# A change to a kernel

A Trainium2 kernel in Tile for eight cores. Each change is traced through the code before it is run; then its result is given, and at the end why.

## The inputs

From the reference program:

~~~python
kernel_name = 'mk_seq_preln_d2_jaxref_r8_e3ba84'
~~~

The reference program's inputs, by name, type and shape, before any split over the cores:

~~~text
L0_attn_x: bfloat16 [16, 512, 128]
L0_attn_Wq: bfloat16 [128, 128]
L0_attn_bq: bfloat16 [128]
L0_attn_Wk: bfloat16 [128, 128]
L0_attn_bk: bfloat16 [128]
L0_attn_Wv: bfloat16 [128, 128]
L0_attn_bv: bfloat16 [128]
L0_attn_Wo: bfloat16 [128, 128]
L0_attn_bo: bfloat16 [128]
L0_attn_m: bfloat16 [16]
L0_ffn_gate_w: bfloat16 [8, 128]
L0_ffn_gate_bias: bfloat16 [8]
L0_ffn_w1: bfloat16 [8, 128, 128]
L0_ffn_w3: bfloat16 [8, 128, 128]
L0_ffn_w2: bfloat16 [8, 128, 128]
L0_ffn_sw1: bfloat16 [256, 128]
L0_ffn_sw3: bfloat16 [256, 128]
L0_ffn_sw2: bfloat16 [128, 256]
L1_attn_Wq: bfloat16 [128, 128]
L1_attn_Wk: bfloat16 [128, 128]
L1_attn_Wv: bfloat16 [128, 128]
L1_attn_Wo: bfloat16 [128, 128]
L1_ffn_norm_weight: bfloat16 [128]
L1_ffn_router_weight: bfloat16 [16, 128]
L1_ffn_router_bias: bfloat16 [16]
L1_ffn_fc1_weight: bfloat16 [16, 512, 128]
L1_ffn_fc1_bias: bfloat16 [16, 512]
L1_ffn_fc2_weight: bfloat16 [16, 128, 512]
L1_ffn_fc2_bias: bfloat16 [16, 128]
~~~

## The kernel

This version passes the check below. Parts that the changes do not touch are left out, as marked.

~~~python
import math
import concourse.bass as bass
import concourse.tile as tile
from concourse import mybir
from concourse.libnrt import PhysicalAddress, get_dma_mask_from_physical, logical_to_physical_core_id
F32 = mybir.dt.float32
BF = mybir.dt.bfloat16
AF = mybir.ActivationFunctionType
ALU = mybir.AluOpType
AX = mybir.AxisListType
GROUPS = [list(range(8))]
NT = 8
# ... lines 13 to 17 left out
def kernel(tc, ins, outs):
    nc = tc.nc
    out = outs[0]
    V, S, G, T = nc.vector, nc.scalar, nc.gpsimd, nc.tensor
    import contextlib
    with contextlib.ExitStack() as st:
        cst = st.enter_context(tc.sbuf_pool(name="cst", bufs=1))
# ... lines 25 to 28 left out
        psO = st.enter_context(tc.psum_pool(name="psO", bufs=2))
        def po(dt=F32):
            return psO.tile([128, 512] if dt == F32 else [128, 1024], dt, name="po")
        def pa():
            return psA.tile([128, 2, 512], F32, name="pa")
        def pb(dt=F32, shape=None):
            t = psB.tile([128, 512] if dt == F32 else [128, 1024], dt, name="pb")
            return t
        xb = cst.tile([128, NT, 128], BF, name="xb")
# ... lines 38 to 51 left out
        m16 = cst.tile([16, 1], BF, name="m16")
        nc.sync.dma_start(out=m16[:], in_=ins["L0_attn_m"][:].unsqueeze(1))
        boB = cst.tile([128, 128], BF, name="boB")
# ... lines 55 to 61 stand in the diff
        nc.sync.dma_start(out=w2n[:, 0:2, :], in_=ins["L0_ffn_sw2"][:, :].rearrange("d (e i) -> d e i", i=128))
        nc.sync.dma_start(out=w1n[:, 2:10, :], in_=ins["L0_ffn_w1"][:, :, :].rearrange("e i d -> i e d"))
        nc.sync.dma_start(out=w3n[:, 2:10, :], in_=ins["L0_ffn_w3"][:, :, :].rearrange("e i d -> i e d"))
# ... lines 65 to 88 left out
        onesf = cst.tile([128, 128], F32, name="onesf")
        G.memset(onesf[:], 1.0)
        e16a = cst.tile([16, 16, 8], F32, name="e16a")
        G.affine_select(out=e16a[:], in_=onesf[0:16, :].rearrange("p (a b) -> p a b", a=16), pattern=[[-1, 16], [0, 8]], compare_op=ALU.is_equal, fill=0.0, base=0, channel_multiplier=1)
# ... lines 93 to 97 left out
        G.affine_select(out=identf[:], in_=onesf[:], pattern=[[-1, 128]], compare_op=ALU.is_equal, fill=0.0, base=0, channel_multiplier=1)
# ... lines 99 to 102 left out
        va = cst.tile([128, NT, 16, 9], BF, name="va")
        def consts2():
# ... lines 105 to 112 left out
            bmp = pb()
# ... lines 114 to 122 left out
            V.tensor_reduce(out=q4[:], in_=identf[:].rearrange("p (c j) -> p j c", j=4), axis=AX.X, op=ALU.add)
            scp = pb()
# ... lines 125 to 134 left out
        def ln_parts(y, x, a, b, on_act=False, pool=False, lag=False):
# ... lines 136 to 142 left out
            V.tensor_scalar(rs[:], mv[:, :, 1], a, b, ALU.mult, ALU.add)
            if lag:
                yield
            if on_act:
                S.activation(rs[:], rs[:], AF.Ln)
                S.activation(rs[:], rs[:], AF.Exp, scale=-0.5)
# ... lines 149 to 157 left out
        def tr_psum(srcs, wide=False):
            p = psA.tile([128, 2048], BF, name="pa") if wide else pb(BF)
            for i, s in enumerate(srcs):
                T.transpose(out=p[:, i * 128:(i + 1) * 128], in_=s, identity=ident[:])
            return p[:, 0:len(srcs) * 128].rearrange("p (n f) -> p n f", n=len(srcs))
        def weave(*gens):
            gens = list(gens)
            while gens:
                gens = [g for g in gens if next(g, "end") != "end"]
# ... lines 167 to 182 left out
        f1T = cst.tile([128, 64, 128], BF, name="f1T", tag="f1T")
# ... lines 184 to 191 left out
        def expert_weights(lo, hi, on_act, wide=False):
            for c in range(lo, hi):
                for fn, fT in zip(fns.pop(c), (f1T, f2T)):
                    p = psA.tile([128, 2048], BF, name="pa") if wide == "both" or (wide and fT is f1T) else pb(BF)
# ... lines 196 to 199 left out
                    src = p[:, 0:1024].rearrange("p (n f) -> p n f", n=8)
                    if on_act:
                        S.copy(out=fT[:, 8 * c:8 * c + 8, :], in_=src)
                    else:
                        V.tensor_copy(fT[:, 8 * c:8 * c + 8, :], src)
# ... lines 205 to 209 left out
        y0 = cst.tile([128, NT, 128], BF, name="y0", tag="y0")
        y0T = cst.tile([128, NT, 128], BF, name="y0T", tag="y0T")
        qk = cst.tile([128, NT, 256], BF, name="qk", tag="qk")
        qkv = cst.tile([128, NT, 384], BF, name="qkv", tag="qkv")
        qT = cst.tile([128, NT, 128], BF, name="qT", tag="qT")
        x1 = cst.tile([128, NT, 128], F32, name="x1", tag="x1")
        man = {mybir.EngineType.PE, mybir.EngineType.Activation, mybir.EngineType.DVE, mybir.EngineType.Pool}
        def residual():
            G.tensor_tensor(out=x1[:], in0=xb[:], in1=boB[:].unsqueeze(1).to_broadcast([128, NT, 128]), op=ALU.add)
            yield
        def lin_attn(s):
            sl = slice(4 * s, 4 * s + 4)
            S.copy(out=y0T[:, sl, :], in_=tr_psum([y0[:, 4 * s + t, :] for t in range(4)]))
            yield
            ss = wk.tile([128, 128], F32, name="ss", bufs=2)
            for tp in (2 * s, 2 * s + 1):
# ... lines 226 to 229 left out
                (V.tensor_copy if tp == 2 else S.copy)(out=qkv[:, 2 * tp:2 * tp + 2, :], in_=p[:, :, 0:384])
                sq = wk.tile([128, 2, 256], F32, name="sq", tag="f2k")
                src = qkv[:, 2 * tp:2 * tp + 2, 0:256]
                if tp == 1:
                    G.tensor_tensor(out=sq[:], in0=src, in1=src, op=ALU.mult)
                else:
                    S.activation(sq[:], src, AF.Square)
                V.tensor_reduce(out=ss[:, (tp % 2) * 64:(tp % 2) * 64 + 64], in_=sq[:].rearrange("p t (h d) -> p (t h) d", d=8), axis=AX.X, op=ALU.add)
# ... lines 238 to 242 left out
            S.activation(rn[:], ss[:], AF.Exp, scale=-0.5)
# ... lines 244 to 249 left out
            p = po()
# ... lines 251 to 254 left out
            S.copy(out=qT[:, sl, :], in_=tr_psum([qk[:, 4 * s + t, 0:128] for t in range(4)]))
            yield
            p2 = po()
# ... lines 258 to 261 left out
            p3 = po()
            for t in range(4):
                T.matmul(p3[:, t * 128:(t + 1) * 128], lhsT=qT[:, 4 * s + t, :], rhs=mm[:], start=True, stop=True)
            V.tensor_tensor(out=x1[:, sl, :], in0=p3[:].rearrange("p (t d) -> p t d", t=4), in1=x1[:, sl, :], op=ALU.add)
            yield
        s16 = cst.tile([16, 1], F32, name="s16")
        def head_scale():
            G.tensor_scalar(s16[:], m16[:], -80.0, None, ALU.max)
            S.activation(s16[:], s16[:], AF.Exp, scale=-1.0)
            yield
            V.tensor_scalar(s16[:], s16[:], 1.0, None, ALU.add)
            V.reciprocal(s16[:], s16[:])
            S.activation(s16[:], s16[:], AF.Exp, scale=-math.log(512.0))
            yield
        with tc.manual_schedule(engines=man):
            warm = po()
            for _ in range(12):
                T.matmul(warm[:], lhsT=z128[:, 0:128], rhs=z128[:], start=True, stop=True)
            weave(*[ln_parts(y0[:, 4 * s:4 * s + 4, :], xb[:, 4 * s:4 * s + 4, :], 1.0, 1e-5, True) for s in range(2)], head_scale())
# ... lines 281 to 285 left out
        y1 = cst.tile([128, NT, 128], F32, name="y1", tag="y1")
        y1Tl = cst.tile([128, NT, 128], BF, name="y1Tl", tag="y1Tf")
# ... lines 288 to 294 stand in the diff
        rw4 = cst.tile([128, 2, 48], BF, name="rw4")
        ebase = cst.tile([128, 1], F32, name="ebase")
        def gate_w():
# ... lines 298 to 300 left out
            gwp = pb(BF)
# ... lines 302 to 304 left out
        def gate_front(s):
            sl = slice(4 * s, 4 * s + 4)
            yield from ln_parts(y1[:, sl, :], x1[:, sl, :], 1.0, 1e-5, True, True)
            if s == 0:
                gps.append(po())
            gp = gps[0]
            p = pb()
            for t in range(4):
                T.transpose(out=p[:, t * 128:(t + 1) * 128], in_=y1[:, 4 * s + t, :], identity=identf[:])
            S.copy(out=y1T[:, sl, :], in_=p[:].rearrange("p (t d) -> p t d", t=4))
# ... lines 315 to 320 left out
        def gate_back():
            gp = gps[0]
            gl = wk.tile([128, NT, 8], F32, name="gl")
            g1 = wk.tile([128, NT], F32, name="g1")
            gpv = gp[:, 0:64].rearrange("p (t e) -> p t e", e=8)
            bc = lambda a: a[:].unsqueeze(2).to_broadcast([128, NT, 8])
# ... lines 327 to 331 left out
            g2 = wk.tile([128, NT], F32, name="g2")
            V.tensor_reduce(out=g2[:], in_=gl[:], axis=AX.X, op=ALU.add)
            V.reciprocal(g2[:], g2[:])
            V.tensor_tensor(out=gl[:], in0=gl[:], in1=bc(g2), op=ALU.mult)
            sb = wk.tile([128, NT, 8], F32, name="sb")
            V.tensor_tensor(out=sb[:], in0=gl[:], in1=gbias[:].unsqueeze(1).to_broadcast([128, NT, 8]), op=ALU.add)
            V.tensor_reduce(out=g1[:], in_=sb[:], axis=AX.X, op=ALU.max)
            eq = wk.tile([128, NT, 8], F32, name="eq")
            V.tensor_tensor(out=eq[:], in0=sb[:], in1=bc(g1), op=ALU.is_ge)
            V.scalar_tensor_tensor(out=eq[:], in0=eq[:], scalar=-1e30, in1=sb[:], op0=ALU.mult, op1=ALU.add)
# ... lines 342 to 345 left out
            gtp = pb(BF)
# ... lines 347 to 356 left out
        def moe0():
            accs, yvs, hs = [], [], {}
            for s in range(2):
                yvs.append(y1T[:, 4 * s:4 * s + 4, :].rearrange("p t f -> p (t f)"))
            def second(s, e):
                h = hs.pop((s, e))
                for t in range(4):
                    T.matmul(accs[s][:, t * 128:(t + 1) * 128], lhsT=h[:, t * 128:(t + 1) * 128], rhs=w2T[:, e, :], start=(e == 0 and t == 0), stop=(e == 9), skip_group_check=True)
                if e == 9:
                    sl = slice(4 * s, 4 * s + 4)
                    V.tensor_tensor(out=x2[:, sl, :], in0=accs[s][:].rearrange("p (t d) -> p t d", t=4), in1=x1[:, sl, :], op=ALU.add)
# ... lines 368 to 370 left out
            def bcast(n):
                p = pb()
# ... lines 373 to 386 left out
            def front(n):
                s, e = units[n]
                if 9 <= n < 14 and n % 3 == 0:
                    a, b = pb(), pb()
# ... lines 391 to 397 left out
                if n > 7 and n % 2:
                    bs = wk.tile([128, 512], BF, name="bs")
                    S.copy(out=bs[:], in_=b[:])
# ... lines 401 to 410 left out
            accs.extend([po(), po()])
# ... lines 412 to 418 left out
            second(*units[0])
# ... lines 420 to 423 left out
            second(*units[1])
# ... lines 425 to 427 left out
            for n in range(4, 20):
# ... lines 429 to 436 left out
                second(*units[n - 2])
                yield units[n]
            second(*units[-2])
            second(*units[-1])
# ... lines 441 to 448 stand in the diff
        def attn_in(s, gap=0):
            sl = slice(4 * s, 4 * s + 4)
            cp = S.copy if s == 0 else V.tensor_copy
            for _ in ln_parts(y2[:, sl, :], x2[:, sl, :], 1.0, 1e-5):
                yield
                yield from idle(gap)
            cp(out=y2T[:, s, :].rearrange("d (p t) -> d t p", t=4), in_=tr_psum([y2[:, 4 * s + t, :] for t in range(4)]))
            yield
            yield from idle(gap)
            p = pb()
            T.matmul(p[:], lhsT=waT[:, 1, :], rhs=y2T[:, s, :], start=True, stop=True)
            cp(out=k1T[:, s, :], in_=p[:])
            p = pb()
            T.matmul(p[:], lhsT=waT[:, 0, :], rhs=y2T[:, s, :], start=True, stop=True)
            cp(out=q1T[:, s, :], in_=p[:])
            yield
            p = pb()
            for t in range(4):
                T.matmul(p[:, t * 128:(t + 1) * 128], lhsT=y2T[:, s, t * 128:(t + 1) * 128], rhs=waT[:, 2, :], start=True, stop=True)
            cp(out=va[:, sl, :, 0:8], in_=p[:].rearrange("p (t h d) -> p t h d", t=4, d=8))
            yield
        def head_keys(s, r):
            km = wk.tile([128, 4, 512], BF, name="km", bufs=2)
            for j in range(4):
                V.tensor_scalar(km[:, j, :], k1T[:, s, :], m16s[s][:, 4 * r + j:4 * r + j + 1], None, ALU.mult)
            return km
        def smm(dst, km, s, j, kt):
            T.matmul(dst, lhsT=km[:, j, kt * 128:(kt + 1) * 128], rhs=q1T[:, s, kt * 128:512], start=True, stop=True)
        def causal(dg, n):
            G.affine_select(out=dg, in_=dg, pattern=([[0, n]] if n > 1 else []) + [[1, 128]], compare_op=ALU.is_ge, fill=0.0, base=0, channel_multiplier=-1)
        def score_unit(s, r, j, km, grp):
            p = pa()
            if j < 4:
# ... lines 482 to 485 left out
                S.activation(pt[:], p[:].rearrange("p a b -> p (a b)"), AF.Exp, scale=isc)
# ... lines 487 to 492 left out
                grp.append(pt)
            else:
# ... lines 495 to 497 left out
                S.activation(pk[:].rearrange("p j c -> p (j c)"), p[:].rearrange("p a b -> p (a b)"), AF.Exp, scale=isc)
                causal(pk[:, :, 0:128], 4)
                grp.append(pk)
# ... lines 501 to 511 left out
        def bound(s):
            q2 = []
            for i, src in enumerate((k1T, q1T)):
                q2.append(wk.tile([128, 512], BF, name="q2", tag="xg", bufs=4))
                (G if s else V).tensor_tensor(out=q2[i][:], in0=src[:, s, :], in1=src[:, s, :], op=ALU.mult)
# ... lines 517 to 520 left out
            for i in range(2):
                p = pb()
# ... lines 523 to 530 left out
        def bound_flag():
            okm = wk.tile([128, 1], BF, name="okm")
            V.tensor_tensor(out=okm[:], in0=okp[:, 0:1], in1=okp[:, 1:2], op=ALU.mult)
            p = pb()
            T.matmul(p[0:1, 0:1], lhsT=okm[:], rhs=ones[:, 0:1], start=True, stop=True)
            V.tensor_scalar(flA[:], p[0:1, 0:1], 127.5, None, ALU.is_lt)
            yield
        o1s = [cst.tile([128, 4, 16, 8], BF, name="o1%d" % s) for s in range(2)]
        def norm(s, oa, lo, hi):
            n = hi - lo
            pvs = []
            for i in range(2):
                pv = oa[i][:, 0:288].rearrange("p (q h d) -> p q h d", q=2, d=9)[:, :, lo:hi, :]
                rc = wk.tile([128, 2, 16], F32, name="rc")
                V.reciprocal(rc[:, :, 0:n], pv[:, :, :, 8])
                pvs.append((pv, rc))
            for i, (pv, rc) in enumerate(pvs):
                V.tensor_tensor(out=o1s[s][:, 2 * i:2 * i + 2, lo:hi, :], in0=pv[:, :, :, 0:8], in1=rc[:, :, 0:n].unsqueeze(3).to_broadcast([128, 2, n, 8]), op=ALU.mult)
# ... lines 549 to 637 left out
        def route_logits(s):
            if s:
                p = pb(BF)
# ... lines 641 to 645 left out
            else:
                V.tensor_copy(xnT[:, 0:4, :], tr_psum([xn[:, t, :] for t in range(4)]))
            yield
            sl = slice(4 * s, 4 * s + 4)
            p = pb()
# ... lines 651 to 653 left out
            (S.copy if s else V.tensor_copy)(out=lg[:, :, sl], in_=p[:, 0:64].rearrange("p (t e) -> p e t", t=4))
            if s:
                yield
        def softmax_weights(s):
            sl = slice(4 * s, 4 * s + 4)
            lb = wk.tile([128, 4, 16], F32, name="lb")
            V.tensor_tensor(out=lb[:], in0=lg[:, :, sl].rearrange("p e t -> p t e"), in1=rbias[:].unsqueeze(1).to_broadcast([128, 4, 16]), op=ALU.add)
# ... lines 661 to 674 left out
        def slots(s, gap=0):
            sl = slice(4 * s, 4 * s + 4)
            lt = po() if s else pb()
# ... lines 678 to 704 left out
            p = (po if s else pb)(BF)
# ... lines 706 to 710 left out
            p = po() if s else pb()
# ... lines 712 to 715 left out
            for i in range(2):
                V.scalar_tensor_tensor(out=pv_[:, i, :, :], in0=p[:, 32 * i:32 * i + 32].rearrange("p (h e) -> p h e", h=2), scalar=1.0,
                                       in1=sl_[:, i, :].rearrange("p (h e) -> p h e", h=2), op0=ALU.add, op1=ALU.mult)
            yield
        def one_hot_rows(s):
            sl = slice(4 * s, 4 * s + 4)
            for t in range(4 * s, 4 * s + 4):
                V.tensor_tensor(out=OH[:, t, :, :, :], in0=pos[:, t, :].rearrange("p (g j) -> p g j", j=4).unsqueeze(2).to_broadcast([128, 4, C, 4]),
                                in1=iota1[:].unsqueeze(1).to_broadcast([128, 4, C, 4]), op=ALU.is_equal)
                yield
            V.scalar_tensor_tensor(out=pos[:, sl, :], in0=pos[:, sl, :], scalar=float(C), in1=pos[:, sl, :], op0=ALU.is_le, op1=ALU.mult)
        def oh(t, g):
            return OH[:, t, g, :, :].rearrange("p c j -> p (c j)")
        def gathers(s):
            for q in (2 * s, 2 * s + 1):
                p = pa()[:, 0, :]
                for i in range(2):
                    T.matmul(p[:], lhsT=xn[:, 2 * q + i, :], rhs=OH[:, 2 * q + i, :, :, :].rearrange("p g c j -> p (g c j)"), start=(i == 0), stop=(i == 1))
# ... lines 734 to 746 stand in the diff
        def wa_weights():
            S.copy(out=waT[:], in_=tr_psum([wan[:, i, :] for i in range(4)]))
# ... lines 749 to 752 left out
        with tc.manual_schedule(engines=man):
            rcg = router_consts()
            ew = chain(expert_weights(0, 1, True, True), expert_weights(1, 2, True))
            def steps_(*gs):
                for g in gs:
                    next(g, None)
                    yield
            weave(chain(lin_attn(0), gate_front(0)), chain(lin_attn(1), gate_front(1)), chain(residual(), late_consts()), chain(idle(2), lw, gate_w(), wa_weights()), chain(idle(8), steps_(ew, ew)),
                  chain(idle(5), steps_(rcg), idle(1), steps_(rcg, rcg, rcg, rcg)))
            gb = gate_back()
            next(gb)
            next(rcg, None)
            m = moe0()
            for _ in range(2):
                next(ew)
            next(m)
            next(rcg, None)
            for _ in range(2):
                next(ew)
            weave(gb)
            next(rcg, None)
            next(m)
            weave(rcg, ew)
            fill = expert_weights(2, 7, False)
            side, bd = attn_in(0), bound(0)
            for s, e in m:
                if s == 1 and e in (4, 6, 7, 8):
                    next(side)
                if (s, e) == (1, 8):
                    next(bd)
                if e == -1:
                    S.preload_act_table_set(LNEXP)
                    weave(bd)
                    kms[(0, 0)] = head_keys(0, 0)
            weave(side)
            weave(steps_(fill, fill))
        oas = [None, None]
        with tc.manual_schedule(engines=man2):
# ... lines 791 to 794 left out
            def do_pv():
                s, r, j = queue.pop(0)[1]
                if r == 0 and j == 0:
                    oas[s] = [po(), po()]
# ... lines 799 to 807 left out
            for n, (s, r, j) in enumerate(units):
# ... lines 809 to 816 left out
                if j < 4:
                    queue.append((n + (5 if (s, r) == (1, 0) and j == 0 else 2 if r == 3 else 3), (s, r, j)))
                for _ in range(2 if len(queue) > 4 else 1):
                    if queue and queue[0][0] <= n and do_pv():
                        side = chain(side, after(0), slots(0, 3), one_hot_rows(0), softmax_weights(0))
                if n == 39:
                    norm(1, oas[1], 0, 12)
                next(side, None)
                if n >= 15:
                    next(fill, None)
            while queue:
                do_pv()
                next(side, None)
            norm(1, oas[1], 12, 16)
            weave(side, fill)
            g0, pr = gathers(0), attn_proj(1, o1s[1])
            S.preload_act_table(AF.Gelu)
            next(g0)
            next(pr)
            next(g0)
            next(pr)
        def safe_attention(s):
            o1 = o1s[s]
            with tc.For_i(0, 16, 1) as h:
                hd = bass.ds(h, 1)
                km = wk.tile([128, 512], BF, name="km1", tag="sa", bufs=3)
                V.tensor_scalar(km[:], k1T[:, s, :], m16p[:, hd], None, ALU.mult)
                for qt in range(4):
                    n = (qt + 1) * 128
                    p = pa()
                    T.matmul(p[:, 0, 0:n], lhsT=q1T[:, s, qt * 128:n], rhs=km[:, 0:n], start=True, stop=True)
                    sc = wk.tile([128, 512], F32, name="sc", tag="f2k")
                    S.activation(sc[:, 0:n], p[:, 0, 0:n], AF.Copy, scale=isc)
                    G.affine_select(out=sc[:, n - 128:n], in_=sc[:, n - 128:n], pattern=[[-1, 128]], compare_op=ALU.is_ge, fill=-1e30, base=0, channel_multiplier=1)
                    nm = wk.tile([128, 1], F32, name="nm")
                    V.tensor_reduce(out=nm[:], in_=sc[:, 0:n], axis=AX.X, op=ALU.max)
                    V.tensor_scalar(nm[:], nm[:], -1.0, None, ALU.mult)
                    pq = wk.tile([128, 512], BF, name="pq", tag="xg", bufs=4)
                    S.activation(pq[:, 0:n], sc[:, 0:n], AF.Exp, bias=nm[:, 0:1])
                    pt = wk.tile([128, 512], BF, name="pt", tag="h", bufs=4)
                    V.tensor_copy(pt[:, 0:n].rearrange("p (k f) -> p k f", f=128), tr_psum([pq[:, k * 128:(k + 1) * 128] for k in range(qt + 1)]))
                    p2 = pb()[:, 0:9]
# ... lines 859 to 863 left out
        rvA = nc.values_load(flA[0:1, 0:1], min_val=0, max_val=1)
        with tc.If(rvA != 0):
            safe_attention(0)
            weave(chain(attn_proj(0, o1s[0]), route(0), slots(0), one_hot_rows(0), softmax_weights(0)))
            weave(gathers(0))
            safe_attention(1)
            weave(attn_proj(1, o1s[1]))
        yt = cst.tile([128, 4, 4, 128], BF, name="yt", tag="y1Tf")
        yts = cst.tile([128, 4, 4, 128], BF, name="yts", tag="x1")
        f1p, hhs, yqs = {}, {}, {}
        def fc1(s, g):
            p = f1p[(s, g)] = pa()
            for i in range(2):
                e0 = 4 * g + 2 * i
                T.matmul(p[:, i, :].rearrange("p (a s) -> p a s", a=8), lhsT=b1n[:], rhs=ident[:, 4 * e0:4 * e0 + 8].unsqueeze(2).to_broadcast([128, 8, 64]), start=True, stop=False, skip_group_check=True)
                for k in range(8):
                    T.matmul(p[:, i, k * 64:(k + 1) * 64], lhsT=f1T[:, 4 * e0 + k, :], rhs=XE[:, e0 + k // 4, 2 * s:2 * s + 2, :].rearrange("p q s -> p (q s)"), start=False, stop=True, skip_group_check=True)
                yield
        def gelu(s, g):
            hh = hhs[(s, g)] = wk.tile([128, 4, 4, 64], BF, name="hh", tag="PT", bufs=9)
# ... lines 884 to 896 stand in the diff
        lsb = cst.tile([128, 16], F32, name="lsb")
        DL = cst.tile([128, 8, 2], F32, name="DL")
        tha = cst.tile([128, 8, 3], F32, name="tha")
        def lists():
            p = pb()
            T.matmul(p[:, 0:16], lhsT=m8x[:].rearrange("k s h r -> k (s h r)"), rhs=sel16[:], start=True, stop=True)
            V.tensor_copy(lsb[:], p[:, 0:16])
        def exchange(dst, src, **pattern):
            with tc.collective(replica_groups=GROUPS, shared_outs=[dst], sems=1) as cc:
                (recv,) = cc.sems
                inc = cc.remote_dma_broadcast_einops(dst, src, remote_sem=recv, **pattern)
                cc.wait_inc(recv, inc, acquire=[dst])
        def search():
# ... lines 910 to 919 left out
            for r in range(ROUNDS):
                new = wk.tile([128, 2, K + 1], F32, name="cand")
                for e in range(2):
                    pc = po()
# ... lines 924 to 927 left out
                    V.tensor_scalar(ok[:], pc[:, 0:K], 512.0, 0.0, ALU.is_ge, ALU.add, accum_out=nk[:])
                    if e == 0 and 0 < r < ROUNDS - 1:
                        bt = wk.tile([128, 2, K + 1], F32, name="base")
                        V.tensor_tensor(out=bt[:], in0=fws[:, r, :].unsqueeze(1).to_broadcast([128, 2, K + 1]), in1=cand[:, :, 0:1].to_broadcast([128, 2, K + 1]), op=ALU.add)
                        base = bt[:]
                    if r == ROUNDS - 1:
                        V.scalar_tensor_tensor(out=thr[:, e:e + 1], in0=nk[:], scalar=steps[:, r + 1:r + 2], in1=cand[:, e, 0:1], op0=ALU.mult, op1=ALU.add)
# ... lines 935 to 938 left out
                    V.scalar_tensor_tensor(out=new[:, e, :], in0=nk[:].to_broadcast([128, K + 1]), scalar=steps[:, r + 1:r + 2], in1=base[:, e, :], op0=ALU.mult, op1=ALU.add)
# ... lines 940 to 946 left out
        sel = cst.tile([128, NT, 16], F32, name="sel")
        gf = cst.tile([128, NT, 16], F32, name="gf")
        gn = cst.tile([128, NT, 16], BF, name="gn")
        gsl = cst.tile([128, 16], F32, name="gsl")
        def gates():
            gs = wk.tile([128, NT], F32, name="gs")
# ... lines 953 to 958 stand in the diff
                V.tensor_reduce(out=gs[:, sl], in_=gf[:, sl, :], axis=AX.X, op=ALU.add)
            for sl in sls:
                V.tensor_scalar(gs[:, sl], gs[:, sl], 1e-37, None, ALU.max)
            for sl in sls:
                V.reciprocal(gs[:, sl], gs[:, sl])
            for sl in sls:
                V.tensor_tensor(out=gn[:, sl, :], in0=gf[:, sl, :], in1=gs[:, sl].unsqueeze(2).to_broadcast([128, 4, 16]), op=ALU.mult)
        def slot_gates(s):
            pg = pa()[:, 0, :]
            for q in range(2):
                for g in range(4):
# ... lines 970 to 1016 stand in the diff
            ew = expert_weights(7, 8, True, True)
            go(F[0, 0], F[0, 0])
            gelu(0, 0)
            go(F[0, 1], F[0, 1])
            gelu(0, 1)
            next(lnp)
            rl, B, sw = route_logits(1), slots(1), softmax_weights(1)
            go(ew, ew)
            second(0, 0)
            go(rl)
            go(F[0, 2], B, rl, F[0, 2])
            gelu(0, 2)
            second(0, 1)
            go(ew, ew, F[0, 3], F[0, 3])
            gelu(0, 3)
            second(0, 2)
            go(B, sw, B, sw, B, sw, sw, B, B, B, B)
            go(B)
            lists()
            exchange(DL[:], lsb[:], rearrange="R p (S c) -> S p R c")
            go(B)
            back(0, 0)
            back(0, 1)
            second(0, 3)
            go(sw, sw, sw)
            go(h1, h1, g1, h1, h1, g1)
            S_ = search()
            go(S_, h1)
# ... lines 1045 to 1077 stand in the diff
            widths = wk.tile([128, 9], F32, name="widths", bufs=1)
            for r in range(9):
                V.memset(widths[:, r:r + 1], -1.0 if r == 0 else 2.0 * 8.0 ** -r)
# ... lines 1081 to 1086 left out
            p = pb()
# ... lines 1088 to 1090 left out
            p = pb()
            T.matmul(p[:, 0:1], lhsT=onesf[0:1, :], rhs=rr[:], start=True, stop=True)
# ... lines 1093 to 1096 left out
            with tc.For_i(0, 8, 1) as j:
                V.tensor_copy(Dc[:].rearrange("p e (r t) -> p e r t", t=8), Dall[:, :, bass.ds(j * 16, 16)].rearrange("p r (e t) -> p e r t", e=2))
                V.tensor_copy(th[:], steps[:, 0:1].to_broadcast([128, 2]))
                with tc.For_i(1, 9, 1) as r:
                    cd = wk.tile([128, 2, 7], F32, name="cd", bufs=1)
                    V.scalar_tensor_tensor(out=cd[:], in0=frac[:, 1:8].unsqueeze(1).to_broadcast([128, 2, 7]), scalar=steps[:, bass.ds(r, 1)], in1=th[:].unsqueeze(2).to_broadcast([128, 2, 7]), op0=ALU.mult, op1=ALU.add)
                    ge = wk.tile([128, 2, 7, 64], BF, name="ge", tag="f2k")
                    V.tensor_tensor(out=ge[:], in0=Dc[:].unsqueeze(2).to_broadcast([128, 2, 7, 64]), in1=cd[:].unsqueeze(3).to_broadcast([128, 2, 7, 64]), op=ALU.is_ge)
                    pc = pb()
# ... lines 1106 to 1108 left out
                    V.tensor_reduce(out=cnt[:], in_=pc[:, 0:112].rearrange("p (k b) -> p k b", b=8), axis=AX.X, op=ALU.add)
                    ok = wk.tile([128, 2, 7], F32, name="ok7", bufs=1)
                    nk = wk.tile([128, 2], F32, name="nk7", bufs=1)
                    for e in range(2):
# ... lines 1113 to 1122 stand in the diff
            V.tensor_copy(b1T[:], bp[:, 0:64])
            lw_ = wk.tile([128, NT, 16], F32, name="lw_", bufs=1)
            V.tensor_copy(lw_[:], gn[:])
            xw = wk.tile([128, 1024], BF, name="PT", bufs=9)
            V.tensor_scalar(xw[:], xnT[:].rearrange("p t f -> p (t f)"), nwT[:, 0:1], None, ALU.mult)
            with tc.For_i(0, 16, 1) as e:
                with tc.For_i(0, 2, 1) as hf:
# ... lines 1130 to 1136 stand in the diff
                        p = pb()
                        T.matmul(p[:, 0:128], lhsT=esel[:, bass.ds(e, 1), :].rearrange("p a f -> p (a f)"), rhs=b2n[:], start=True, stop=False)
                        for f in range(4):
                            c0 = (f % 2) * 512 + t * 128
                            T.matmul(p[:, 0:128], lhsT=hd[f // 2][:, c0:c0 + 128], rhs=f2T[:, bass.ds(4 * e + f, 1), :].rearrange("p a f -> p (a f)"), start=False, stop=(f == 3))
                        V.scalar_tensor_tensor(out=x3[:, bass.ds(4 * hf + t, 1), :].rearrange("p a f -> p (a f)"), in0=p[:, 0:128], scalar=lw_[:, bass.ds(4 * hf + t, 1), bass.ds(e, 1)].rearrange("p a e -> p (a e)"), in1=x3[:, bass.ds(4 * hf + t, 1), :].rearrange("p a f -> p (a f)"), op0=ALU.mult, op1=ALU.add)
# ... lines 1143 to 1160 stand in the diff
                to = PhysicalAddress.from_phys(dst)
                reach = get_dma_mask_from_physical(arm.pa.phys, dst)
# ... lines 1163 to 1173 stand in the diff
~~~

## The check

Each version is built for the chip and then run in the instruction-level simulator with its race detector on. The run must end, and the outputs must be finite and agree with the reference within bounds. A version can fail by a data race, a semaphore race, a deadlock, NaN or inf, wrong values, a read of memory that it has not written, or a refusal by the build. The simulator fills memory that was never written with NaN and refuses most reads of bytes that still belong to an earlier tile. Tile gives a tile its slot at its first write; tiles of one tag take their slots in the order in which the code first writes them, while other ready work may be reordered; a deadlock over slots is found when the kernel is built.

## Change 1, to the kernel above

~~~diff
--- before.py
+++ after.py
@@ -55,7 +55,7 @@
         nc.sync.dma_start(out=boB[:], in_=ins["L0_attn_bo"][:].partition_broadcast(128))
         wo0 = cst.tile([128, 128], BF, name="wo0")
         nc.sync.dma_start(out=wo0[:], in_=ins["L0_attn_Wo"][:, :])
-        wn3 = cst.tile([128, 30, 128], BF, name="wn3")
+        wn3 = cst.tile([128, 30, 128], BF, name="wn3", tag="wn3")
         w1n, w3n, w2n = wn3[:, 0:10, :], wn3[:, 10:20, :], wn3[:, 20:30, :]
         nc.sync.dma_start(out=w1n[:, 0:2, :], in_=ins["L0_ffn_sw1"][:, :].rearrange("(e i) d -> i e d", i=128))
         nc.sync.dma_start(out=w3n[:, 0:2, :], in_=ins["L0_ffn_sw3"][:, :].rearrange("(e i) d -> i e d", i=128))
@@ -288,7 +288,7 @@
         y1T = cst.tile([128, NT, 128], BF, name="y1T")
         gB = [cst.tile([128, 8, 4, 128], BF, name="gB%d" % s, tag="gB%d" % s) for s in range(2)]
         gd = dram.tile([2, 8, 4, 128], BF, name="gd")
-        x2 = cst.tile([128, NT, 128], F32, name="x2")
+        x2 = cst.tile([128, NT, 128], F32, name="x2", tag="x2")
         gps = []
         gwT = cst.tile([128, 8], BF, name="gwT")
         gg = cst.tile([128, 2, 2, 8, 4], BF, name="gg")
@@ -441,8 +441,8 @@
             yield (1, 10)
         y2 = cst.tile([128, NT, 128], BF, name="y2", tag="qkv")
         y2T = cst.tile([128, 2, 512], BF, name="y2T", tag="qT")
-        q1T = cst.tile([128, 2, 512], BF, name="q1T")
-        k1T = cst.tile([128, 2, 512], BF, name="k1T")
+        q1T = cst.tile([128, 2, 512], BF, name="q1T", tag="q1T")
+        k1T = cst.tile([128, 2, 512], BF, name="k1T", tag="k1T")
         x3 = cst.tile([128, NT, 128], F32, name="x3")
         isc = 1.0 / math.sqrt(8.0)
         kms = {}
@@ -734,13 +734,13 @@
                 S.activation(XE[:, :, q, :].rearrange("p (g j) c -> p g j c", j=4), p[:].rearrange("p (g c j) -> p g j c", g=4, j=4), AF.Copy, scale=nwT[:, 0:1])
                 yield
         OHT = cst.tile([128, NT, 4, 128], BF, name="OHT", tag="gB1")
-        def one_hots(s):
-            for t in range(4 * s, 4 * s + 4):
+        def one_hots(lo, hi):
+            for t in range(lo, hi):
                 S.copy(out=OHT[:, t, :, :], in_=tr_psum([oh(t, g) for g in range(4)]))
                 yield
-        def one_hots2(t):
+        def one_hots2(t, cp=S.copy):
             p = tr_psum([oh(t + i, g) for i in range(2) for g in range(4)], True)
-            S.copy(out=OHT[:, t:t + 2, :, :].rearrange("p t g f -> p (t g) f"), in_=p)
+            cp(out=OHT[:, t:t + 2, :, :].rearrange("p t g f -> p (t g) f"), in_=p)
         def call(f):
             f()
             yield
@@ -884,13 +884,14 @@
             S.activation(hh[:].rearrange("p e f s -> p (e f s)"), f1p.pop((s, g))[:].rearrange("p a b -> p (a b)"), AF.Gelu)
         def second(s, g):
             hh = hhs.pop((s, g))
-            p = pb()
+            p = (po if (s, g) == (1, 3) else pb)()
             T.matmul(p[:, 0:256], lhsT=b2n[:], rhs=esel[:, 4 * g:4 * g + 4, 0:64], start=True, stop=False, skip_group_check=True)
             for e in range(4):
                 for f in range(4):
                     T.matmul(p[:, e * 64:(e + 1) * 64], lhsT=f2T[:, 16 * g + 4 * e + f, :], rhs=hh[:, e, f, :], start=False, stop=(f == 3), skip_group_check=True)
             yq = yqs[(s, g)] = wk.tile([128, 2, C, 4], BF, name="yq", bufs=4)
-            S.copy(out=yq[:], in_=p[:, 0:256].rearrange("p (e q s) -> p q s e", e=4, q=2))
+            cp = lambda: S.copy(out=yq[:], in_=p[:, 0:256].rearrange("p (e q s) -> p q s e", e=4, q=2))
+            return cp if (s, g) == (1, 3) else cp()
         def back(s, g, cp=None):
             yq = yqs.pop((s, g))
             (cp or S.copy)(out=yt[:, g, 2 * s:2 * s + 2, :], in_=tr_psum([yq[:, q, :, :].rearrange("p s e -> p (s e)") for q in range(2)]))
@@ -953,6 +954,7 @@
             sls = [slice(4 * s, 4 * s + 4) for s in range(2)]
             for sl in sls:
                 V.tensor_tensor(out=sel[:, sl, :].rearrange("p t (r e) -> p t r e", e=2), in0=lg[:, :, sl].rearrange("p (r e) t -> p t r e", e=2), in1=tha[:, :, 0:2].unsqueeze(1).to_broadcast([128, 4, 8, 2]), op=ALU.is_ge)
+            yield
             for sl in sls:
                 V.tensor_tensor(out=gf[:, sl, :], in0=eg[:, sl, :], in1=sel[:, sl, :], op=ALU.mult)
             for sl in sls:
@@ -970,47 +972,44 @@
                     for i in range(2):
                         t = 4 * s + 2 * q + i
                         T.matmul(pg[:, 16 * q + 4 * g:16 * q + 4 * g + 4], lhsT=oh(t, g), rhs=gn[:, t, 4 * g:4 * g + 4], start=(i == 0), stop=(i == 1))
+            yield
             gm = wk.tile([128, 8, 4], F32, name="gm")
             V.tensor_tensor(out=gm[:], in0=pg[:, 0:32].rearrange("p (a j) -> p a j", j=4), in1=q4[:].unsqueeze(1).to_broadcast([128, 8, 4]), op=ALU.mult)
             V.tensor_reduce(out=gsl[:, 8 * s:8 * s + 8], in_=gm[:], axis=AX.X, op=ALU.add)
-        def back_scaled(s, g):
+            yield
+        def scale(q, g, src, act):
+            f = S.activation if act else V.tensor_scalar
+            sc = gsl[:, 4 * q + g:4 * q + g + 1]
+            f(yts[:, g, q, :], src, *((AF.Copy,) if act else (sc, None, ALU.mult)), **({"scale": sc} if act else {}))
+        def turned(s, g):
             yq = yqs.pop((s, g))
-            p = tr_psum([yq[:, q, :, :].rearrange("p s e -> p (s e)") for q in range(2)], True)
-            q0 = 2 * s
-            S.activation(yts[:, g, q0, :], p[:, 0, :], AF.Copy, scale=gsl[:, 4 * q0 + g:4 * q0 + g + 1])
-            V.tensor_scalar(yts[:, g, q0 + 1, :], p[:, 1, :], gsl[:, 4 * q0 + 4 + g:4 * q0 + 5 + g], None, ALU.mult)
+            return tr_psum([yq[:, q, :, :].rearrange("p s e -> p (s e)") for q in range(2)], g < 2)
         def scaled(q, act, groups=range(4)):
             for g in groups:
-                sc = gsl[:, 4 * q + g:4 * q + g + 1]
-                if g in act:
-                    S.activation(yts[:, g, q, :], yt[:, g, q, :], AF.Copy, scale=sc)
-                else:
-                    V.tensor_scalar(yts[:, g, q, :], yt[:, g, q, :], sc, None, ALU.mult)
+                scale(q, g, yt[:, g, q, :], g in act)
         def scatter(q):
             acc = po()[:, 0:256]
             for g in range(4):
                 for i in range(2):
                     T.matmul(acc[:, i * 128:(i + 1) * 128], lhsT=OHT[:, 2 * q + i, g, :], rhs=yts[:, g, q, :], start=(g == 0 and i == 0), stop=(g == 3), skip_group_check=True)
             return acc
-        okB = cst.tile([128, 1], F32, name="okB")
         flB = cst.tile([1, 1], mybir.dt.int32, name="flB")
         def leftover_flag():
             los = wk.tile([128, 1], F32, name="los")
             V.tensor_reduce(out=los[:], in_=tha[:, :, 2], axis=AX.X, op=ALU.max)
             yield
             p = po()
-            T.matmul(p[:, 0:1], lhsT=onesf[:], rhs=los[:], start=True, stop=True)
+            T.matmul(p[0:1, 0:1], lhsT=los[:], rhs=onesf[:, 0:1], start=True, stop=True)
             V.tensor_scalar(flB[:], p[0:1, 0:1], 0.5, None, ALU.is_ge)
-            V.tensor_scalar(okB[:], p[:, 0:1], 0.5, None, ALU.is_lt)
         def go(*gens):
             for g in gens:
                 next(g, None)
         ob = cst.tile([128, NT, 128], BF, name="ob", tag="qk")
         def output(q, acc):
-            V.scalar_tensor_tensor(out=ob[:, 2 * q:2 * q + 2, :], in0=acc.rearrange("p (t d) -> p t d", t=2), scalar=okB[:, 0:1], in1=x3[:, 2 * q:2 * q + 2, :], op0=ALU.mult, op1=ALU.add)
+            V.tensor_tensor(out=ob[:, 2 * q:2 * q + 2, :], in0=acc.rearrange("p (t d) -> p t d", t=2), in1=x3[:, 2 * q:2 * q + 2, :], op=ALU.add)
         with tc.manual_schedule(engines=man):
             g1 = gathers(1)
-            oh0, oh1, h1 = one_hots(0), one_hots(1), one_hot_rows(1)
+            ohs, h1 = one_hots(2, 8), one_hot_rows(1)
             F = {k: fc1(*k) for k in [(s, g) for s in range(2) for g in range(4)]}
             lnp = ln_parts(xn[:, 4:8, :], x3[:, 4:8, :], 1.0 + 1e-5, 1e-10, pool=True)
             next(lnp)
@@ -1045,33 +1044,33 @@
             back(0, 2)
             go(S_, S_)
             back(0, 3)
-            go(oh0, F[1, 0], S_, F[1, 0])
+            one_hots2(0)
+            go(F[1, 0], S_, F[1, 0])
             gelu(1, 0)
-            go(S_, oh0, oh0, S_, F[1, 1], oh0, S_, F[1, 1])
+            go(S_, ohs, F[1, 1], S_, ohs, F[1, 1], S_)
             gelu(1, 1)
-            go(S_)
-            go(F[1, 2], oh1, S_, F[1, 2])
+            go(ohs, F[1, 2], S_, ohs, F[1, 2])
             gelu(1, 2)
-            go(oh1)
             weave(S_)
             exchange(tha[:], thr[:], repeat="R p e -> S p R e")
             second(1, 0)
+            go(ohs, ohs)
             go(F[1, 3], F[1, 3])
             gelu(1, 3)
-            gates()
-            lf = leftover_flag()
-            next(lf)
+            gt, lf = gates(), leftover_flag()
+            go(gt, lf, gt, lf)
             second(1, 1)
-            slot_gates(0)
+            sg = [slot_gates(s) for s in range(2)]
+            go(*sg)
+            rvB = nc.values_load(flB[0:1, 0:1], min_val=0, max_val=1)
+            go(sg[0])
             scaled(0, ())
-            slot_gates(1)
-            next(lf, None)
+            scaled(1, (1, 2, 3))
+            go(sg[1])
             second(1, 2)
-            one_hots2(6)
             a0 = scatter(0)
-            scaled(1, (3,))
             output(0, a0)
-            second(1, 3)
+            yq3 = second(1, 3)
         Dall = cst.tile([128, 8, 128], F32, name="Dall", tag="qkv")
         exchange(Dall[:], lg[:].rearrange("p e t -> p (e t)"), repeat="R p f -> S p R f")
         def full_thresholds():
@@ -1113,10 +1112,11 @@
                         V.tensor_scalar(ok[:, e, :], cnt[:, 7 * e:7 * e + 7], 512.0, 0.0, ALU.is_ge, ALU.add, accum_out=nk[:, e:e + 1])
                     V.scalar_tensor_tensor(out=th[:], in0=nk[:], scalar=steps[:, bass.ds(r, 1)], in1=th[:], op0=ALU.mult, op1=ALU.add)
                 V.tensor_copy(tha[:, bass.ds(j, 1), 0:2].rearrange("p j e -> p (j e)"), th[:])
-        rvB = nc.values_load(flB[0:1, 0:1], min_val=0, max_val=1)
         with tc.If(rvB != 0):
+            V.memset(gsl[:], 0.0)
+            V.memset(yts[:, :, 1, :], 0.0)
             full_thresholds()
-            gates()
+            weave(gates())
             bp = pb(BF)
             T.transpose(out=bp[:, 0:64], in_=b1n[0:64, :], identity=ident[0:64, 0:64])
             b1T = wk.tile([128, 64], F32, name="b1T", bufs=1)
@@ -1130,7 +1130,7 @@
                     hd = [wk.tile([128, 1024], BF, name="PT", bufs=9) for _ in range(2)]
                     for fp in range(2):
                         for i in range(2):
-                            p = po()
+                            p = pb()
                             T.matmul(p[:], lhsT=f1T[:, bass.ds(4 * e + 2 * fp + i, 1), :].rearrange("p a f -> p (a f)"), rhs=xw[:, bass.ds(hf * 512, 512)], start=True, stop=True)
                             S.activation(hd[fp][:, i * 512:(i + 1) * 512], p[:], AF.Gelu, bias=b1T[:, bass.ds(4 * e + 2 * fp + i, 1)])
                     for t in range(4):
@@ -1143,18 +1143,26 @@
             V.tensor_copy(ob[:, 0:2, :], x3[:, 0:2, :])
         with tc.manual_schedule(engines=man):
             a1 = scatter(1)
+            yq3()
+            y = [turned(1, 0), turned(1, 1)]
+            y += [turned(1, 2), turned(1, 3)]
             output(1, a1)
-            back_scaled(1, 0)
-            back_scaled(1, 1)
-            back_scaled(1, 2)
-            back_scaled(1, 3)
+            for g in range(2):
+                scale(2, g, y[g][:, 0, :], g == 0)
+            for g in range(2, 4):
+                scale(2, g, y[g][:, 0, :], g == 2)
             a2 = scatter(2)
+            for g in range(4):
+                scale(3, g, y[g][:, 1, :], g % 2 == 1)
             output(2, a2)
             output(3, scatter(3))
         pid = nc.partition_id()
         outv = out[:, :, :].rearrange("(r b) (p h t) d -> b h p r (t d)", b=2, h=2, t=2)
-        fin = cst.tile([128, 4, 8, 256], BF, name="fin", tag="f1T")
-        with tc.collective(replica_groups=GROUPS, shared_outs=[fin[:]], sems=4) as cc:
+        fin = [cst.tile([128, 8, 256], BF, name="fin" + t, tag=t)[:] for t in ("y1", "x2", "wn3")]
+        fin.append([cst.tile([128, 4, 256], BF, name="fin" + t, tag=t)[:] for t in ("k1T", "q1T")])
+        def slot(q, rank):
+            return fin[q][:, rank, :] if q < 3 else fin[3][rank // 4][:, rank % 4, :]
+        with tc.collective(replica_groups=GROUPS, shared_outs=fin[:3] + fin[3], sems=4) as cc:
             for arm in tc.SwitchCoreId([mybir.EngineType.Pool], n=512):
                 rank = arm.logical % 8
                 dst = logical_to_physical_core_id(arm.logical - rank, arm.node_id_4, trn_type="TRN2")
@@ -1163,11 +1171,13 @@
                 lanes = [e for e in range(16) if reach >> e & 1][-8:]
                 mask = sum(1 << e for e in lanes)
                 for q in range(4):
-                    cc.remote_dma(fin[:, q, rank, :], ob[:, 2 * q:2 * q + 2, :].rearrange("p t d -> p (t d)"),
+                    cc.remote_dma(slot(q, rank), ob[:, 2 * q:2 * q + 2, :].rearrange("p t d -> p (t d)"),
                                   remote_sem=cc.sems[q], pid=to.pnc, routing_id=to.rid, dma_engine_mask=mask)
                 if rank == 0:
                     for q in range(4):
-                        cc.wait_inc(cc.sems[q], 64, acquire=[fin[:, q, :, :]])
+                        cc.wait_inc(cc.sems[q], 64, acquire=[fin[q]] if q < 3 else fin[3])
         with tc.If(pid == 0):
-            for q in range(4):
-                (nc.sync, nc.scalar)[q % 2].dma_start(out=outv[q // 2][q % 2], in_=fin[:, q, :, :])
+            for q in range(3):
+                (nc.sync, nc.scalar)[q % 2].dma_start(out=outv[q // 2][q % 2], in_=fin[q])
+            for i in range(2):
+                (nc.scalar, nc.sync)[i].dma_start(out=outv[1][1][:, 4 * i:4 * i + 4, :], in_=fin[3][i])
~~~

### Trace

1. The hunks in order.
- `wn3`, `x2`, `q1T` and `k1T` get explicit tags.
- `one_hots` takes `(lo, hi)`, and `one_hots2` gains `cp`.
- `second(1, 3)` takes its PSUM tile from `po` and returns its evacuation as a closure.
- `gates` and `slot_gates` gain yields.
- `scale` and `turned` replace `back_scaled`.
- `okB` goes, the flag matmul shrinks to one element, and `output` becomes a plain add.
- The tail schedule is reordered, and `rvB` is loaded earlier.
- The `rvB` branch zeroes `gsl` and `yts[:, :, 1, :]`, and its FFN uses `pb`.
- The last block runs `yq3()`, four `turned` and eight `scale`.
- `fin` becomes five tiles under the tags y1, x2, wn3, k1T and q1T. `slot`, the waits and the output DMAs follow.

2. Sizes of the new `fin` tiles. `[128, 8, 256]` BF is 4096 bytes per partition. `y1` and `x2` are 8*128*4 = 4096, and `wn3` is 30*128*2 = 7680. `[128, 4, 256]` BF is 2048, and `k1T` and `q1T` are 2*512*2 = 2048. No slot grows, so space adds nothing. The first three explicit tags repeat the default tag; so do the last two.

3. Could a late reader still need an old tile of those tags? `k1T` and `q1T` are last read in `safe_attention`, inside `tc.If(rvA != 0)`, ahead of the tail. `x2` is read by `attn_in` and, in left-out lines, presumably by the projection; `y1` by the gate transposes. Every printed reader precedes the `fin` tiles in code order, so their releases can come first. A left-out tile that shares tag "y1" would also be written before `fin`. No printed use of an old tile follows.

4. `one_hots(2, 8)` yields six times, for t = 2..7. `one_hots2(0)` writes t = 0 and 1. Calls on `ohs`: two in the `F[1, 1]` line, two in the `F[1, 2]` line, two in `go(ohs, ohs)`. That is six, so all of `OHT` is written before `scatter(0)` reads t = 0, 1, and before the last, `scatter(3)`, reads 6, 7. `weave(S_)` drains the search whatever was stepped before. The default `cp=S.copy` matches the old call.

5. The psA tiles around there. `one_hots2(0)` takes a wide `pa`, evacuated by ScalarE before `F[1, 0]` takes one. `gelu(1, 0)` precedes `F[1, 1]` and `gelu(1, 1)` precedes `F[1, 2]`, so at most one fc1 tile is open. `go(*sg)` opens two `pa` tiles at once, after `gelu(1, 3)`. Does psA have two slots? Its `bufs` stands in left-out lines. A single buffer would be needed for trouble here, and each tile is two banks; the printed lines do not show that. VectorE frees each at `gm`, before `turned` takes two wide ones.

6. Generator steps. `go(gt, lf, gt, lf)`: `gt` writes `sel` and yields; `lf` writes `los` and yields; `gt` finishes `gn`; `lf` runs the matmul and writes `flB`. Then `go(*sg)` runs the matmuls that read `gn`, already issued. `go(sg[0])` fills `gsl[:, 0:8]`, and `scaled(0)` and `scaled(1)` read columns 0..7. `go(sg[1])` fills 8..15, read only in the last block. All columns have a writer first. In the branch, `weave(gates())` drains the generator fully.

7. The flag. `lhsT=los[:]` is [128, 1] and `rhs=onesf[:, 0:1]` is [128, 1], so the product is [1, 1], matching `p[0:1, 0:1]`. It is the same sum as before on partition 0. `values_load` reads `flB` after its write, under Tile's dependency. Could PE or Pool hang waiting? The write needs the flag matmul and `los`, both earlier on their queues, so no cycle forms. The register is used only later by `tc.If(rvB != 0)`, with no rewrite of `flB` between.

8. The po slots (bufs=2). After the search: the flag tile in X, `a0` in Y, `second(1, 3)` in X once `flB` has read it. Then `a1` takes Y, which `output(0, a0)` released. `yq3()` reads X, `a2` takes X, and `scatter(3)` takes Y after `output(1, a1)`. In issue order PE writes `a1` before `yq3`, and that needs only Y. No wait points backwards. Across the branch only X is held, and the branch's printed tiles are all `pb`, the FFN one included, so X is not contested.

9. The deferred closure. `yq` is entered in `yqs` inside `second`, and written by `yq3()` before `turned(1, 3)` pops and transposes it. With `bufs=4` the tiles (1,0) to (1,3) fit, the group-0 ones having been consumed by `back`. For the other groups `cp()` runs at once, so their behaviour is unchanged.

10. `turned`. Groups 0 and 1 take wide psA tiles, groups 2 and 3 take `pb(BF)`. Four tiles are live until `scale(3, g, …)`. If psB had a single slot, `turned(1, 3)` would wait for a reader issued after it; could that be? The passing front takes `a, b = pb(), pb()` together, which makes at least two likely. `scale` reads bf16 from PSUM, which ScalarE and VectorE may do, and writes `yts` in SBUF. One tile is read by ScalarE for q=2 and VectorE for q=3 in places (`y[0]`, `y[2]`); the Trainium skill's PSUM page calls that a collision only at the same time, and Tile serializes same-bank pairs within a tensor.

11. Values without `okB`. With no leftover, the old factor was 1, so `output` is equal. With one, q=0 is overwritten by `V.tensor_copy(ob[:, 0:2, :], x3[:, 0:2, :])`, q=1 scatters zeroed `yts`, and q=2, 3 are scaled by `gsl` of 0. Then x3 alone, updated by the loop, comes out. `scatter(1)` follows the branch, so the zeroing is in time. In the usual path `scaled(1, …)` has written all four groups.

12. The last collective. For q < 3, ranks 0..7 fill `fin[q][:, rank, :]`, 256 elements each. For q = 3, rank 0 gives tile 0 column 0, rank 3 tile 0 column 3, rank 7 tile 1 column 3. Semaphore count: eight senders on eight lanes make 64, as the constant says. `acquire` is a list in both cases, and for q = 3 names both tiles. Output slices `4*i:4*i+4` of `outv[1][1]` cover 0..3 and 4..7, shape [128, 4, 256] on both sides. Could a peer write while rank 0 still uses the bytes? All five are in `shared_outs`, and the old readers precede them.

13. Weighing. No certain fault appears. The riskiest new access is `yq3()` reading a po bank across the branch; the `p = pb()` in the branch and the two-slot rotation of step 8 close it. What remains is the early `values_load` in a manual block and left-out pool sizes. The forecast is a pass.

Verdict before the run: it passes the check (chance of passing: 77 in 100).

### Result

The version passed the check.

## Why change 1 passed

A near version deadlocked:

~~~text
concourse.bass_interp.DeadlockException: Deadlock detected!
Tile po_3188 (needed by I-3068, BassTileConditionalBlock from kernel.py::1115) is waiting for a slot of tag 'po' (without tag= or offset=, a tile's tag is its name) of pool 'psO' (bufs=2); only 1 of that tag's slots is held (by po_3039), but this control-flow block can't start until as many are free as its body uses.
If the tiles on a line above must be live at the same time, raise bufs= for their tag or give some of them another tag.
Core 0, ins I-3242, InstMatmult from kernel.py::888 deadlocked waiting for instruction I-3155, InstMatmult from kernel.py::1119 to start in instruction I-3242
[cut]
~~~

From that version to this one (the hunks that bear on the fault; 8 others are left out):

~~~diff
--- before.py
+++ after.py
@@ -885,5 +885,5 @@
         def second(s, g):
             hh = hhs.pop((s, g))
-            p = pb()
+            p = (po if (s, g) == (1, 3) else pb)()
             T.matmul(p[:, 0:256], lhsT=b2n[:], rhs=esel[:, 4 * g:4 * g + 4, 0:64], start=True, stop=False, skip_group_check=True)
             for e in range(4):
@@ -891,5 +891,6 @@
                     T.matmul(p[:, e * 64:(e + 1) * 64], lhsT=f2T[:, 16 * g + 4 * e + f, :], rhs=hh[:, e, f, :], start=False, stop=(f == 3), skip_group_check=True)
             yq = yqs[(s, g)] = wk.tile([128, 2, C, 4], BF, name="yq", bufs=4)
-            S.copy(out=yq[:], in_=p[:, 0:256].rearrange("p (e q s) -> p q s e", e=4, q=2))
+            cp = lambda: S.copy(out=yq[:], in_=p[:, 0:256].rearrange("p (e q s) -> p q s e", e=4, q=2))
+            return cp if (s, g) == (1, 3) else cp()
         def back(s, g, cp=None):
             yq = yqs.pop((s, g))
@@ -1047,15 +1045,15 @@
             go(S_, S_)
             back(0, 3)
+            one_hots2(0)
             go(F[1, 0], S_, F[1, 0])
             gelu(1, 0)
-            go(oh0, S_, oh0, oh0, S_, F[1, 1], oh0, S_, F[1, 1])
+            go(S_, ohs, F[1, 1], S_, ohs, F[1, 1], S_)
             gelu(1, 1)
-            go(S_)
-            go(F[1, 2], oh1, S_, F[1, 2])
+            go(ohs, F[1, 2], S_, ohs, F[1, 2])
             gelu(1, 2)
-            go(oh1)
             weave(S_)
             exchange(tha[:], thr[:], repeat="R p e -> S p R e")
             second(1, 0)
+            go(ohs, ohs)
             go(F[1, 3], F[1, 3])
             gelu(1, 3)
@@ -1112,6 +1113,7 @@
                     V.scalar_tensor_tensor(out=th[:], in0=nk[:], scalar=steps[:, bass.ds(r, 1)], in1=th[:], op0=ALU.mult, op1=ALU.add)
                 V.tensor_copy(tha[:, bass.ds(j, 1), 0:2].rearrange("p j e -> p (j e)"), th[:])
-        rvB = nc.values_load(flB[0:1, 0:1], min_val=0, max_val=1)
         with tc.If(rvB != 0):
+            V.memset(gsl[:], 0.0)
+            V.memset(yts[:, :, 1, :], 0.0)
             full_thresholds()
             weave(gates())
@@ -1129,5 +1131,5 @@
                     for fp in range(2):
                         for i in range(2):
-                            p = po()
+                            p = pb()
                             T.matmul(p[:], lhsT=f1T[:, bass.ds(4 * e + 2 * fp + i, 1), :].rearrange("p a f -> p (a f)"), rhs=xw[:, bass.ds(hf * 512, 512)], start=True, stop=True)
                             S.activation(hd[fp][:, i * 512:(i + 1) * 512], p[:], AF.Gelu, bias=b1T[:, bass.ds(4 * e + 2 * fp + i, 1)])
~~~

The easiest place to break was the `po` tag, with `bufs=2`, around `tc.If(rvB != 0)`. As the message puts it, this control-flow block can't start until as many `po` slots are free as its body uses.

In the near version one `po` slot was still held when the branch was to start; the message names its holder, po_3039. The FFN body inside the branch took `p = po()`, and the message names that conditional block as needing `po` slots with one held by po_3039. Which line wrote po_3039 is not shown, since that version's schedule around the branch is left out; a `scatter` result kept for an `output` after the branch is likely. The named matmul in `second` (line 888) has a later instruction number than the one at line 1119, which is the branch's transpose into `bp`, and waits for that one to start. The build reported a deadlock, so no program existed.

The passing version also holds a `po` tile across the branch, the one `second(1, 3)` fills and `yq3()` reads. What keeps it right is `p = pb()` in the FFN loop: the printed body now asks for no `po` slot. The changed line and the held tile are both in this diff. After the branch `a1` takes the other slot, which `output(0, a0)` frees, and `a2` follows `yq3()`.

On a chip. No chip run of this version is shown, and a pass in the simulator leaves that open.

The trace in hindsight. Step 8 decided it: it found the `po` tile held across the branch and closed it with the branch's tiles being `pb`. That is the near version's fault, absent here. Step 8 loosely says X is not contested without the rule that the whole block waits for its slots; the conclusion stands. Step 12 recounts: 8 senders on 8 lanes make 64, as `wait_inc` declares. Step 4 recounts: six `ohs` calls, t = 2 to 7. Steps 3 and 5 rested on left-out lines (psA's `bufs`, unprinted readers); step 10 argued psB's two slots from `a, b = pb(), pb()`. The pass settles those for the build and simulator, and the early `values_load` doubt too.

To carry over. When a PSUM tile is kept live across a Tile conditional block, count the slots of its tag that the block's body uses against those still free at its start.
